# Gated cross-attention and expert block: input load chunks, start-up waits, the tensor-engine step order and the ring of the final expert sum

A Trainium2 kernel in raw Bass, reviewed for correctness before it was run.

## The reference

~~~python
import numpy as np
import jax
import jax.numpy as jnp
def _softmax(x, axis=-1):
    return jax.nn.softmax(x, axis=axis)
def _gelu(x):
    return jax.nn.gelu(x, approximate=True)
def _silu(x):
    return jax.nn.silu(x)
def _sigmoid(x):
    return jax.nn.sigmoid(x)
def _layernorm(x, axis=-1, eps=1e-05):
    m = jnp.mean(x, axis=axis, keepdims=True)
    v = jnp.var(x, axis=axis, keepdims=True)
    return (x - m) / jnp.sqrt(v + eps)
def _scatter_add(tgt, idx, src, axis=0):
    return tgt.at[idx].add(src)
def _segment_sum(src, seg, n):
    return jax.ops.segment_sum(src, seg, n)
kernel_name = 'mk_flamingo_gated_d1_seqx_r8_4ade9b'
def setup_inputs(seed: int=0):
    np.random.seed(seed)
    _w = jnp.asarray
    def _rec_inputs():
        import jax
        import jax.numpy as jnp
        _rk = jax.random.key(seed)
        x = -0.0003929 + 0.9999 * jax.random.normal(jax.random.fold_in(_rk, 1), (64, 128, 128), jnp.float32)
        _lenS = 128 - jax.random.randint(jax.random.fold_in(_rk, 7), (64,), 0, max(1, 128 // 4) + 1, jnp.int32)
        _lenS2 = 77 - jax.random.randint(jax.random.fold_in(_rk, 8), (64,), 0, max(1, 77 // 4) + 1, jnp.int32)
        _ctx_768P = jax.random.normal(jax.random.fold_in(_rk, 11), (64, 16, 96), jnp.float32)
        _ctx_768c = jax.random.dirichlet(jax.random.fold_in(_rk, 511), 0.3 * jnp.ones((16,), jnp.float32), (64, 77))
        _ctx_768t = jnp.einsum('bsk,bkd->bsd', _ctx_768c, _ctx_768P)
        _ctx_768t = _ctx_768t * jax.lax.rsqrt(jnp.mean(jnp.square(_ctx_768t)) + 1e-12) * 0.953939
        ctx_768 = 0.00095986 + 0.999812 * (_ctx_768t + 0.3 * jax.random.normal(jax.random.fold_in(_rk, 611), (64, 77, 96), jnp.float32))
        _validS = jnp.arange(128)[None, :] < _lenS[:, None]
        _validS2 = jnp.arange(77)[None, :] < _lenS2[:, None]
        _causal = jnp.tril(jnp.ones((128, 128), dtype=bool))
        mask_BxS2_bf1 = jnp.ones((64, 77), dtype=bool)
        _g = jax.random.normal(jax.random.fold_in(_rk, 9001), (2, 1), jnp.float32)
        _g = jnp.sign(_g) * jnp.maximum(jnp.abs(_g), 1.0) + (_g == 0) * 1.0
        g_xattn = _g[0]
        g_ffn = _g[1]
        return (x, ctx_768, mask_BxS2_bf1, g_xattn, g_ffn)
    x, ctx_768, mask_BxS2_bf1, g_xattn, g_ffn = _rec_inputs()
    def _L0_xattn_setup():
        import jax, jax.numpy as jnp
        import numpy as np
        DIM = 128
        CTX_DIM = 96
        HEADS = 16
        key = jax.random.key(seed)
        ks = jax.random.split(key, 7)
        B, N, M = (4, 512, 32)
        x = jax.random.normal(ks[0], (B, N, DIM), dtype=jnp.float32)
        context = jax.random.normal(ks[1], (B, M, CTX_DIM), dtype=jnp.float32)
        context_mask = jnp.ones((B, M), dtype=bool)
        s_d = 1.0 / np.sqrt(DIM)
        s_c = 1.0 / np.sqrt(CTX_DIM)
        Wq = jax.random.normal(ks[2], (DIM, DIM), dtype=jnp.float32) * s_d
        Wk = jax.random.normal(ks[3], (CTX_DIM, DIM), dtype=jnp.float32) * s_c
        Wv = jax.random.normal(ks[4], (CTX_DIM, DIM), dtype=jnp.float32) * s_c
        Wo = jax.random.normal(ks[5], (DIM, DIM), dtype=jnp.float32) * s_d
        return {'x': x, 'context': context, 'context_mask': context_mask, 'Wq': Wq, 'Wk': Wk, 'Wv': Wv, 'Wo': Wo}
    _L0_xattn_all = _L0_xattn_setup()
    _L0_xattn_in = {k: v for k, v in _L0_xattn_all.items() if k in ('Wq', 'Wk', 'Wv', 'Wo')}
    del _L0_xattn_all
    def _L0_ffn_setup():
        import jax, jax.numpy as jnp
        import numpy as np
        B, S, H, I, E, K = (2, 256, 128, 256, 8, 2)
        key = jax.random.key(seed)
        k1, k2, k3, k4, k5 = jax.random.split(key, 5)
        scale_h = 1.0 / np.sqrt(H)
        scale_i = 1.0 / np.sqrt(I)
        return {'x': jax.random.normal(k1, (B, S, H), dtype=jnp.float32), 'Wg': jax.random.normal(k2, (H, E), dtype=jnp.float32) * scale_h, 'W11': jax.random.normal(k3, (E, H, I), dtype=jnp.float32) * scale_h, 'W12': jax.random.normal(k4, (E, H, I), dtype=jnp.float32) * scale_h, 'W2': jax.random.normal(k5, (E, I, H), dtype=jnp.float32) * scale_i}
    _L0_ffn_all = _L0_ffn_setup()
    _L0_ffn_in = {k: v for k, v in _L0_ffn_all.items() if k in ('Wg', 'W11', 'W12', 'W2')}
    del _L0_ffn_all
    return {'x': x, 'ctx_768': ctx_768, 'mask_BxS2_bf1': mask_BxS2_bf1, 'g_xattn': g_xattn, 'g_ffn': g_ffn, 'L0_xattn_Wq': _L0_xattn_in['Wq'], 'L0_xattn_Wk': _L0_xattn_in['Wk'], 'L0_xattn_Wv': _L0_xattn_in['Wv'], 'L0_xattn_Wo': _L0_xattn_in['Wo'], 'L0_ffn_Wg': _L0_ffn_in['Wg'], 'L0_ffn_W11': _L0_ffn_in['W11'], 'L0_ffn_W12': _L0_ffn_in['W12'], 'L0_ffn_W2': _L0_ffn_in['W2']}
def reference(x, ctx_768, mask_BxS2_bf1, g_xattn, g_ffn, L0_xattn_Wq, L0_xattn_Wk, L0_xattn_Wv, L0_xattn_Wo, L0_ffn_Wg, L0_ffn_W11, L0_ffn_W12, L0_ffn_W2):
    import jax
    import jax.numpy as jnp
    def _L0_xattn_ref(x, context, context_mask, Wq, Wk, Wv, Wo):
        import jax, jax.numpy as jnp
        import numpy as np
        DIM = 128
        CTX_DIM = 96
        HEADS = 16
        B, N, _ = x.shape
        M = context.shape[1]
        hd = DIM // HEADS
        scale = hd ** (-0.5)
        q = (x @ Wq).reshape(B, N, HEADS, hd).transpose(0, 2, 1, 3)
        k = (context @ Wk).reshape(B, M, HEADS, hd).transpose(0, 2, 1, 3)
        v = (context @ Wv).reshape(B, M, HEADS, hd).transpose(0, 2, 1, 3)
        scores = jnp.einsum('bhid,bhjd->bhij', q, k) * scale
        max_neg = -jnp.finfo(scores.dtype).max
        scores = jnp.where(context_mask[:, None, None, :], scores, max_neg)
        attn = jax.nn.softmax(scores, axis=-1)
        out = jnp.einsum('bhij,bhjd->bhid', attn, v)
        out = out.transpose(0, 2, 1, 3).reshape(B, N, DIM)
        return out @ Wo
    def _L0_ffn_ref(x, Wg, W11, W12, W2):
        import jax, jax.numpy as jnp
        import numpy as np
        B, S, H, I, E, K = (2, 256, 128, 256, 8, 2)
        gate_scores = jax.nn.softmax(x @ Wg, axis=-1)
        topk_scores, topk_idx = jax.lax.top_k(gate_scores, K)
        topk_scores = topk_scores / (topk_scores.sum(-1, keepdims=True) + 1e-08)
        gate = jnp.einsum('bsh,ehi->bsei', x, W11)
        value = jnp.einsum('bsh,ehi->bsei', x, W12)
        fused = gate * jax.nn.sigmoid(gate) * value
        expert_out = jnp.einsum('bsei,eih->bseh', fused, W2)
        gathered = jnp.take_along_axis(expert_out, topk_idx[..., None], axis=2)
        out = jnp.sum(topk_scores[..., None] * gathered, axis=2)
        return out
    x = x + jnp.tanh(g_xattn[0]) * _L0_xattn_ref(_layernorm(x, axis=-1), ctx_768, mask_BxS2_bf1, L0_xattn_Wq, L0_xattn_Wk, L0_xattn_Wv, L0_xattn_Wo)
    x = x + jnp.tanh(g_ffn[0]) * _L0_ffn_ref(_layernorm(x, axis=-1), L0_ffn_Wg, L0_ffn_W11, L0_ffn_W12, L0_ffn_W2)
    return x
_drawn_inputs = setup_inputs
def setup_inputs(seed=0):
    import zlib
    import numpy as np
    out = dict(_drawn_inputs(seed))
    spreads = {}
    factors = {}
    for name, (base, spread) in spreads.items():
        noise = np.random.default_rng([zlib.crc32(name.encode()), seed]).standard_normal(out[name].shape)
        drawn = base * np.exp(spread * noise) if base else spread * noise
        out[name] = jnp.asarray(drawn.astype(out[name].dtype))
    for name, factor in factors.items():
        out[name] = (out[name] * factor).astype(out[name].dtype)
    return out
~~~

## The kernel before

This version passed the check below.

Parts that the change does not touch are left out, as marked.

~~~python
from contextlib import ExitStack
import concourse.bass as bass
from concourse import mybir
P = 128
ALU = mybir.AluOpType
ACT = mybir.ActivationFunctionType
F32 = mybir.dt.float32
BF16 = mybir.dt.bfloat16
U8 = mybir.dt.uint8
AX_X = mybir.AxisListType.X
HEADS = 16
TOPK = 2
U32 = mybir.dt.uint32
I32 = mybir.dt.int32
HD = 8
GROUPS = 4
HPG = HEADS // GROUPS
KA = 64
UNROLL = 4
LN_EPS = 1e-5
GATE_EPS = 1e-8
MASKED = 3.3895313892515355e38
def flamingo_block(nc, x, ctx_in, mask, g_xattn, g_ffn, wq, wk, wv, wo, wg, w11, w12, w2, out):
    NB, T, D = x.shape
    C = ctx_in.shape[1]
    M = mask.shape[1]
    E, _, I = w11.shape
    KB = M - KA
    HPC = 8
    RB = HPC * KB
    NC_A = HEADS // 2
    NC_B = HEADS // HPC
    SW = HPG * M
    VW = HD + 1
    IC = I // P
    NTOK = NB * T
    TILES_PAD = E
    TILES = TOPK * NTOK // P + E
    SCALE = float(HD) ** -0.5
    assert T == P and D == P and HEADS * HD == D and RB <= P and SW <= 512
    with ExitStack() as es:
        def sb(name, shape, dt=F32):
            return es.enter_context(nc.sbuf_tensor(name, shape, dt))
        def sem(name):
            return es.enter_context(nc.semaphore(name))
# ... lines 46 to 56 left out
        SLOTS = NTOK + P
        ROW = D + 4
        expert_in = nc.dram_tensor("expert_in", [E * SLOTS + TILES_PAD * P, ROW], F32, kind="Internal")
        expert_out = nc.dram_tensor("expert_out", [TOPK * NTOK, D], F32, kind="Internal")
        pay = sb("pay", [P, UNROLL, TOPK, ROW])
        PADDING = 1 << 20
        padrow = sb("padrow", [P, ROW])
# ... lines 64 to 71 left out
        tile_i = sb("tile_i", [P, 2, TILES], I32)
        gate_d = sb("gate_d", [P, NB, E])
        gate_s = sb("gate_s", [P, 3, NB])
        gate_w = sb("gate_w", [P, TOPK, NB])
        xe = sb("xe", [P, 8, ROW])
        xeT = sb("xeT", [P, 4, P])
        sg = sb("sg", [P, 2, I])
        w1e = sb("w1e", [P, 2, 2 * I])
        ff = sb("ff", [P, 4, I])
        ye = sb("ye", [P, 4, D])
        to = sb("to", [P, 4, 1], U32)
        no_row = sb("no_row", [P, 1], U32)
        CB = 4
        yk = sb("yk", [P, 2, TOPK, CB, D])
        mask_u8 = sb("mask_u8", [P, NB * M], U8)
        mask_b = sb("mask_b", [P, NB, M], BF16)
        ones_b = sb("ones_b", [P, P], BF16)
        band = sb("band", [P, HEADS])
        khead = sb("khead", [P, HEADS])
        vhead = sb("vhead", [P, 2, HEADS])
        neg_half = sb("neg_half", [P, 2])
        eps = sb("eps", [P, 2])
        ctxT = sb("ctxT", [C, UNROLL, 2 * P])
        xn1 = sb("xn1", [P, 2, D])
        xn2 = sb("xn2", [P, 2, D])
        xt = sb("xt", [P, 2, 2 * P])
        vkq = sb("vkq", [P, 2, 2 * D + M + P])
        kbd = sb("kbd", [P, 2, HEADS, M])
        vbd = sb("vbd", [P, UNROLL, 2, HEADS, VW])
        prob = sb("prob", [P, 2, HEADS * M])
# ... lines 102 to 108 left out
        rstd = sb("rstd", [P, UNROLL, 2])
        lrt = sb("lrt", [P, 2, 3, E])
        m8 = sb("m8", [P, 2, E])
        ix8 = sb("ix8", [P, 2, E], U32)
        pick = sb("pick", [P, 2, TOPK, E], BF16)
        iota_e = sb("iota_e", [P, TOPK, E])
        nextrow = sb("nextrow", [P, E])
        row8 = sb("row8", [P, 2, E])
        prow = sb("prow", [P, 2, TOPK, E])
        dest = sb("dest", [P, 2, TOPK], U32)
        ustri = sb("ustri", [P, P], BF16)
        turn_add = sb("turn_add", [P, TOPK], U32)
        s_x = [sem(f"s_x{i}") for i in range(4)]
        s_w = sem("s_w")
        s_wffn = sem("s_wffn")
        s_mask = sem("s_mask")
        s_ctx = [sem(f"s_ctx{i}") for i in range(UNROLL)]
        s_g = sem("s_g")
        const_pool = sem("const_pool")
        const_dve = sem("const_dve")
        const_act = sem("const_act")
        sc_done = sem("sc_done")
        sub_done = sem("sub_done")
        max_done = sem("max_done")
        exp_done = sem("exp_done")
        vkq_done = sem("vkq_done")
        vkq_copied = sem("vkq_copied")
        pa_done = sem("pa_done")
        pb_done = sem("pb_done")
# ... lines 138 to 163 left out
        s_gate = sem("s_gate")
        xe_in = [sem(f"xe_in{i}") for i in range(8)]
        xe_done = sem("xe_done")
        xe_copied = sem("xe_copied")
        h_done = sem("h_done")
        silu_done = sem("silu_done")
        f_done = sem("f_done")
        w1_copied = sem("w1_copied")
        y_done = sem("y_done")
        y_copied = sem("y_copied")
        to_done = sem("to_done")
        y_out = [sem(f"y_out{i}") for i in range(4)]
        s_y = [sem(f"s_y{i}") for i in range(2)]
        s_sum = sem("s_sum")
        s_out = sem("s_out")
        s_half_sum = sem("s_half_sum")
        bn1_done = sem("bn1_done")
        bn2_done = sem("bn2_done")
        mv_done = sem("mv_done")
        var_done = sem("var_done")
        rstd_done = sem("rstd_done")
        xn1_done = sem("xn1_done")
        xn2_done = sem("xn2_done")
        kbd_done = sem("kbd_done")
        kbd2_done = sem("kbd2_done")
        vbd_done = sem("vbd_done")
        class Plan:
            def __init__(self, total, unroll, first, loop0, loop1, last):
                assert first % unroll == 0 and loop0 % unroll == 0 and loop1 % unroll == 0
                self.total, self.unroll, self.first, self.loop0, self.loop1, self.last = total, unroll, first, loop0, loop1, last
        class Step:
            def __init__(self, plan, j, off, looped):
                self.plan, self.j, self.off, self.looped = plan, j, off, looped
            def has(self, lag):
                return self.looped or 0 <= self.plan.unroll * self.j + self.off + lag < self.plan.total
            def n(self, k):
                return self.j * self.plan.unroll + (self.off + k)
# ... lines 201 to 204 left out
            def turn(self, lag, ring=4):
                return self.j * (self.plan.unroll // ring) + (self.off + lag) // ring
        def run(eng, plan, step, before_loop=lambda: None, turn=lambda j, looped: None):
            u = plan.unroll
            for s in range(plan.first, plan.loop0):
# ... lines 210 to 217 left out
            for s in range(plan.loop1, plan.last + 1):
                if s % u == 0:
                    turn(s // u, False)
                step(Step(plan, s // u, s % u, False))
        FIRST, LOOP0 = -UNROLL, 3 * UNROLL
        attend = Plan(NB, UNROLL, FIRST, LOOP0, NB - 2 * UNROLL, NB + 7)
        experts = Plan(TILES, 8, -8, 8, TILES - 8, TILES + 2)
        LAGS = {
            sc_done: (0,), max_done: (0,), sub_done: (0,), exp_done: (-1,), vkq_done: (2,), vkq_copied: (2,),
            pa_done: (-1,), pb_done: (-1,), pc_done: (-1, -2), pa_copied: (-1,), pb_copied: (-1,), pc_copied: (-1, -2),
            xt_done: (3, -4), xt_copied: (3, -4), pv_done: (-1,), wo_done: (-2, -6), rden_done: (-2,), onorm_done: (-2,),
            x1_done: (-3,), wo_taken: (4, -7), bn1_done: (4,), bn2_done: (-3,), mv_done: (4, -3), var_done: (4, -3),
            rstd_done: (4, -3), xn1_done: (3,), xn2_done: (-4,), pay_done: (-6,), max8_done: (-6,), ix8_done: (-6,),
            m8_kept: (-6,), pick_done: (-6,), row8_done: (-7,), prow_done: (-7,), next_done: (-7,), dest_done: (-8,),
            tok_done: (-8,), kbd_done: (2,), kbd2_done: (2,), vbd_done: (1,),
            xe_done: (2,), xe_copied: (2,), h_done: (0,), silu_done: (0,), f_done: (0,), w1_copied: (1,),
            y_done: (-2,), y_copied: (-2,), to_done: (-2,),
        }
        def need(eng, s, signal, step=0):
            first, last = max(LAGS[signal]), min(LAGS[signal])
            if s.looped:
                eng.wait_ge(signal, s.n(step + first + 1))
                return
            count = min(s.n(step) + first + 1, s.plan.total + first - last)
            if count > 0:
                eng.wait_ge(signal, count)
        def batch(t, s, lag):
            return t[:, bass.ds(s.n(lag), 1)] if s.looped else t[:, s.n(lag):s.n(lag) + 1]
        def rows(t, s, lag):
            return batch(t, s, lag).rearrange("p a d -> p (a d)")
        XC = [0, LOOP0 + 4, 29, 46, NB]
        KBD_DVE = 8
        def spread_keys(eng, s, lo, hi):
            return eng.tensor_tensor(out=kbd[:, s.par(2), lo:hi, :],
                                     in0=vkq[:, s.par(2), 2 * D:2 * D + M].unsqueeze(1).to_broadcast([P, hi - lo, M]),
                                     in1=khead[:, lo:hi].unsqueeze(2).to_broadcast([P, hi - lo, M]), op=ALU.mult)
        with ExitStack() as ps_es:
            def pb(name, shape, dt=F32):
                return ps_es.enter_context(nc.psum_tensor(name, shape, dt))
            ps_s = pb("ps_s", [P, GROUPS, 512])
            ps_ao = pb("ps_ao", [P, 512])
            ps_bw = pb("ps_bw", [P, 512])
            ps_c = pb("ps_c", [P, 512])
            ps_t = pb("ps_t", [P, 512])
            block = ps_es.enter_context(nc.Block())
            @block.sync
            def _(sp):
                for k in range(4):
                    sp.dma_start(x_all[:, XC[k]:XC[k + 1], :],
                                 x[XC[k]:XC[k + 1], :, :].rearrange("b t d -> t b d")).then_inc(s_x[k], 16)
                    if k == 0:
                        for dst, src in ((wk_s[0:C, :], wk), (wv_s[0:C, :], wv), (wq_s[:, :], wq),
                                         (wo_s[:, :], wo), (wg_s[:, :], wg)):
                            sp.dma_start(dst, src).then_inc(s_w, 16)
                sp.dma_start(w1_s[:, :, 0:I], w11.rearrange("e h i -> h e i")).then_inc(s_wffn, 16)
                sp.dma_start(w1_s[:, :, I:2 * I], w12.rearrange("e h i -> h e i")).then_inc(s_wffn, 16)
                for e in range(E):
                    sp.dma_start(w2_s[:, e, :, :], w2[e, :, :].rearrange("(c i) h -> i c h", c=IC)).then_inc(s_wffn, 16)
                sp.wait_ge(s_pad, 2)
                for k in range(TILES_PAD):
                    sp.dma_start(expert_in[E * SLOTS + k * P:E * SLOTS + (k + 1) * P, :], padrow[:, :]).then_inc(s_tail, 16)
            @block.gpsimd
            def _(pool):
# ... lines 281 to 283 left out
                pool.memset(ustri[:, :], 1.0).then_inc(const_pool, 1)
                pool.memset(ones_b[:, :], 1.0).then_inc(const_pool, 1)
                pool.memset(eps[:, :], LN_EPS)
                pool.memset(neg_half[:, :], -0.5).then_inc(const_pool, 1)
# ... lines 288 to 312 left out
                pool.iota(iota_e[:, :, :], pattern=[[0, TOPK], [1, E]], base=0, channel_multiplier=0,
                          allow_small_or_imprecise_dtypes=True).then_inc(const_pool, 1)
                pool.iota(nextrow[:, :], pattern=[[SLOTS, E]], base=0, channel_multiplier=0,
                          allow_small_or_imprecise_dtypes=True).then_inc(const_pool, 1)
                pool.memset(turn_add[:, :], UNROLL * T).then_inc(const_pool, 1)
                pool.memset(padrow[:, 0:D], 0.0).then_inc(s_pad, 1)
                pool.memset(padrow[:, D:ROW].bitcast(U32), PADDING).then_inc(s_pad, 1)
                pool.iota(eoff[:, :], pattern=[[SLOTS, E]], base=0, channel_multiplier=0,
                          allow_small_or_imprecise_dtypes=True).then_inc(s_pad, 1)
                pool.iota(iota_t[:, :], pattern=[[1, TILES]], base=0, channel_multiplier=0,
                          allow_small_or_imprecise_dtypes=True).then_inc(s_pad, 1)
                pool.memset(lower[:, :, :], 1.0).then_inc(s_pad, 1)
                pool.memset(no_row[:, :], 0)
# ... lines 326 to 330 left out
                for r in range(UNROLL):
                    pool.iota(pay[:, r, :, D:D + 1].bitcast(I32), pattern=[[NTOK, TOPK]], base=(r - UNROLL) * T, channel_multiplier=1,
                              allow_small_or_imprecise_dtypes=True).then_inc(const_pool, 1)
                CONSTS = 14 + UNROLL + 5 + UNROLL
                pool.wait_ge(const_pool, CONSTS)
                pool.wait_ge(const_dve, 3)
                def step(s):
                    if s.has(4) or s.has(-3):
                        k = s.slot(0)
                        need(pool, s, mv_done)
                        pool.tensor_tensor(out=vare[:, k, :], in0=mv[:, k, :, 1], in1=eps[:, :], op=ALU.add).then_inc(var_done, 1)
                        need(pool, s, var_done)
                        pool.tensor_tensor(out=rstd[:, k, :], in0=vare[:, k, :], in1=neg_half[:, :],
                                           op=ALU.pow).then_inc(rstd_done, 1)
                    if s.has(-7):
                        k = s.par(-7)
                        need(pool, s, wo_taken)
                        need(pool, s, next_done, -1)
                        pool.tensor_tensor(out=row8[:, k, :], in0=lrt[:, s.par(0), 1, :], in1=nextrow[:, :], op=ALU.add).then_inc(row8_done, 1)
                        need(pool, s, row8_done)
                        pool.tensor_tensor(out=prow[:, k, :, :], in0=pick[:, k, :, :],
                                           in1=row8[:, k, :].unsqueeze(1).to_broadcast([P, TOPK, E]), op=ALU.mult).then_inc(prow_done, 1)
                        need(pool, s, prow_done)
                        pool.tensor_tensor(out=nextrow[:, :], in0=nextrow[:, :], in1=lrt[:, s.par(0), 2, :], op=ALU.add).then_inc(next_done, 1)
                    if s.has(-8):
                        need(pool, s, dest_done)
                        need(pool, s, pay_done, -2)
                        tok = pay[:, s.slot(-8), :, D:D + 1].bitcast(U32).rearrange("p k a -> p (k a)")
                        pool.tensor_tensor(out=tok, in0=tok, in1=turn_add[:, :], op=ALU.add).then_inc(tok_done, 1)
                    if s.has(-6):
                        need(pool, s, max8_done)
# ... lines 362 to 377 left out
                    if s.has(2):
                        need(pool, s, sc_done)
                        need(pool, s, vkq_copied)
                        spread_keys(pool, s, KBD_DVE, HEADS).then_inc(kbd_done, 1)
                run(pool, attend, step)
                for r in range(UNROLL):
                    pool.wait_ge(scat[r], NB // UNROLL * TOPK * 16)
            @block.scalar
            def _(act):
                act.dma_start(mask_u8[:, :], mask.rearrange("b m -> (b m)").unsqueeze(0).to_broadcast([P, NB * M])).then_inc(s_mask, 16)
                act.dma_start(gains[:, 0:1], g_xattn.unsqueeze(0).to_broadcast([P, 1])).then_inc(s_g, 16)
                act.dma_start(gains[:, 1:2], g_ffn.unsqueeze(0).to_broadcast([P, 1])).then_inc(s_g, 16)
                def load_ctx(s, lag):
                    k = s.slot(lag)
# ... lines 392 to 397 left out
                def step(s):
                    if s.has(-1):
                        need(act, s, sub_done, -1)
                        act.activation(prob[:, s.par(-1), :], prob[:, s.par(-1), :], ACT.Exp).then_inc(exp_done, 1)
                    if s.has(2):
                        need(act, s, vkq_done)
                        need(act, s, vbd_done, -1)
                        need(act, s, kbd_done, -2)
                        need(act, s, kbd2_done, -2)
                        act.activation(vkq[:, s.par(2), :], ps_t[:, 0:2 * D + M + P], ACT.Copy).then_inc(vkq_copied, 1)
                    if s.has(-1):
                        need(act, s, pa_done)
# ... lines 410 to 414 left out
                        act.activation(probT[:, 1024:1408], ps_c[:, 0:384], ACT.Copy).then_inc(pc_copied, 1)
                    if s.has(3) or s.has(-4):
                        need(act, s, xt_done)
                        act.activation(xt[:, s.par(0), :], ps_t[:, 0:2 * P], ACT.Copy).then_inc(xt_copied, 1)
                    if s.has(6):
                        need(act, s, vkq_done)
                        load_ctx(s, 6)
                run(act, attend, step)
            @block.tensor
            def _(pe):
                pe.wait_ge(const_pool, 14 + UNROLL + 5)
                pe.wait_ge(s_w, 5 * 16)
                pe.wait_ge(const_dve, 2)
                def step(s):
                    if s.has(0):
                        k = s.par(0)
                        need(pe, s, vkq_copied, -2)
                        need(pe, s, kbd_done, -2)
                        need(pe, s, kbd2_done, -2)
                        need(pe, s, sub_done, -1)
                        qT = vkq[:, k, 2 * D + M:]
                        for g in range(GROUPS):
                            pe.matmul(ps_s[:, g, 0:SW], qT, kbd[:, k, g * HPG:(g + 1) * HPG, :].rearrange("p h m -> p (h m)"),
                                      start=True, stop=False)
                        for g in range(GROUPS):
                            last = pe.matmul(ps_s[:, g, 0:SW], ones_b[0:1, :],
                                             mask_b[0:1, s.n(0), :].unsqueeze(1).to_broadcast([1, HPG, M]) if not s.looped else
                                             mask_b[0:1, bass.ds(s.n(0), 1), :].to_broadcast([1, HPG, M]),
                                             start=False, stop=True)
                        last.then_inc(sc_done, 1)
                    if s.has(2):
                        need(pe, s, xt_copied, -1)
                        c = ctxT[:, s.slot(2), :]
                        pe.wait_ge(s_ctx[s.slot(2)], (s.turn(2) + 1) * 16)
                        pe.matmul(ps_t[:, 0:D], c[:, 0:P], wv_s[0:C, :], start=True, stop=True)
                        pe.matmul(ps_t[:, D:2 * D], c[:, P:2 * P], wv_s[0:C, :], start=True, stop=True)
                        pe.matmul(ps_t[:, 2 * D:2 * D + M], wk_s[0:C, :], c[:, KA:KA + M], start=True, stop=True)
                        pe.matmul(ps_t[:, 2 * D + M:2 * D + M + P], wq_s[:, :], xt[:, 1 - s.par(0), 0:P],
                                  start=True, stop=True).then_inc(vkq_done, 1)
                    if s.has(-1):
                        pr = prob[:, s.par(-1), :]
                        need(pe, s, exp_done)
                        need(pe, s, onorm_done)
                        for c in range(NC_A):
                            dst = (ps_ao, ps_bw)[c // 4]
                            if c == 4:
                                need(pe, s, wo_taken)
                            last = pe.transpose(dst[:, (c % 4) * P:(c % 4 + 1) * P], pr[:, c * P:(c + 1) * P], ident[:, :])
                            if c % 4 == 3:
                                last.then_inc((pa_done, pb_done)[c // 4], 1)
                    if s.has(-1) or s.has(-2):
                        need(pe, s, pc_copied, -1)
# ... lines 467 to 475 left out
                    if s.has(3) or s.has(-4):
                        need(pe, s, vkq_copied)
                        need(pe, s, xt_copied, -1)
                        if s.has(3):
# ... lines 480 to 502 left out
                    if s.has(-2) or s.has(-6):
# ... lines 504 to 511 left out
                        if s.has(-6):
                            need(pe, s, pick_done)
                            for col, lhs in ((D + E, ustri), (D + 2 * E, ones_b)):
                                for k in range(TOPK):
                                    last = pe.matmul(ps_bw[:, col:col + E], lhs[:, :], pick[:, s.par(-6), k, :],
                                                     start=(k == 0), stop=(k == TOPK - 1))
                        last.then_inc(wo_done, 1)
                run(pe, attend, step)
            @block.vector
            def _(dve):
                for t in (ps_ao, ps_bw, ps_c, ps_t):
                    last = dve.memset(t[:, :], 0.0)
                dve.wait_ge(s_mask, 16)
                dve.tensor_scalar(out=mask_b[:, :, :].rearrange("p b m -> p (b m)"), in0=mask_u8[:, :],
                                  scalar1=-1.0, scalar2=MASKED, op0=ALU.add, op1=ALU.mult).then_inc(const_dve, 1)
                dve.memset(mv[:, :, :, :], 1.0).then_inc(const_dve, 1)
                dve.wait_ge(const_pool, 10)
                dve.tensor_scalar(out=khead[:, :], in0=band[:, :], scalar1=SCALE, scalar2=None, op0=ALU.mult).then_inc(const_dve, 1)
                dve.wait_ge(const_dve, 3)
                dve.wait_ge(const_act, 1)
                dve.wait_ge(s_x[0], 16)
                def step(s):
                    if s.has(-2):
                        need(dve, s, pv_done, -1)
                        o = ps_ao[:, 0:HEADS * VW].rearrange("p (h d) -> p h d", d=VW)
                        dve.reciprocal(out=rden[:, s.par(0), :], in_=o[:, :, HD]).then_inc(rden_done, 1)
                        need(dve, s, rden_done)
                        dve.tensor_tensor(out=onorm[:, s.par(-2), :, :], in0=o[:, :, 0:HD],
                                          in1=rden[:, s.par(0), :].unsqueeze(2).to_broadcast([P, HEADS, HD]),
                                          op=ALU.mult).then_inc(onorm_done, 1)
                    if s.has(4):
                        dve.bn_stats(out=bnst[:, s.par(0), 0, :], in_=rows(x_all, s, 4)).then_inc(bn1_done, 1)
                    if s.has(-3):
                        need(dve, s, wo_done, -1)
                        dve.scalar_tensor_tensor(out=rows(x_all, s, -3), in0=ps_bw[:, 0:D], scalar=gains[:, 0:1],
                                                 in1=rows(x_all, s, -3), op0=ALU.mult, op1=ALU.add).then_inc(x1_done, 1)
                    if s.has(-8):
                        need(dve, s, prow_done, -1)
                        if s.looped or s.has(-10):
                            dve.wait_ge(scat[s.slot(-10)], (s.turn(-10) + 1) * (TOPK * 16))
                        with nc.allow_low_precision(reason="one term is not zero, a whole number below 2 ** 24"):
                            dve.tensor_reduce(out=dest[:, s.par(-8), :], in_=prow[:, s.par(-8), :, :], axis=AX_X,
                                              op=ALU.add).then_inc(dest_done, 1)
                    need(dve, s, wo_done, -1)
                    need(dve, s, next_done, -2)
                    need(dve, s, x1_done)
                    dve.tensor_copy(out=lrt[:, s.par(0), :, :].rearrange("p a e -> p (a e)"), in_=ps_bw[:, D:D + 3 * E]).then_inc(wo_taken, 1)
                    if s.has(-3):
                        dve.bn_stats(out=bnst[:, s.par(0), 1, :], in_=rows(x_all, s, -3)).then_inc(bn2_done, 1)
                    if s.has(3):
                        need(dve, s, rstd_done, -1)
# ... lines 563 to 565 left out
                        k = s.slot(-1)
                        dve.tensor_scalar(out=xn1[:, s.par(3), :], in0=rows(x_all, s, 3), scalar1=mv[:, k, 0, 0:1],
                                          scalar2=rstd[:, k, 0:1], op0=ALU.subtract, op1=ALU.mult).then_inc(xn1_done, 1)
                    if s.has(-4):
# ... lines 570 to 577 left out
                    if s.has(-6):
# ... lines 579 to 584 left out
                        if s.looped or s.has(-10):
                            dve.wait_ge(scat[s.slot(-6)], (s.turn(-10) + 1) * (TOPK * 16))
                        k = s.slot(-3)
                        for c in range(TOPK):
# ... lines 589 to 597 left out
                    if s.has(4) or s.has(-3):
                        if not s.has(3) or not s.has(-4):
                            need(dve, s, bn1_done)
                            need(dve, s, bn2_done)
# ... lines 602 to 606 left out
                    if s.has(0):
                        sc = ps_s[:, :, 0:SW].rearrange("p g (h m) -> p g h m", m=M)
                        need(dve, s, sc_done)
                        dve.tensor_reduce(out=smax[:, s.par(0), :].rearrange("p (g h) -> p g h", g=GROUPS), in_=sc, axis=AX_X,
                                          op=ALU.max).then_inc(max_done, 1)
                        need(dve, s, max_done)
                        need(dve, s, pc_done, -1)
                        for lo, hi in ((0, KA), (KA, M)):
                            part = prob[:, s.par(0), HEADS * lo:HEADS * hi].rearrange("p (g h m) -> p g h m", g=GROUPS, h=HPG)
                            top = smax[:, s.par(0), :].rearrange("p (g h) -> p g h", g=GROUPS).unsqueeze(3)
                            last = dve.tensor_tensor(out=part, in0=sc[:, :, :, lo:hi],
                                                     in1=top.to_broadcast([P, GROUPS, HPG, hi - lo]), op=ALU.subtract)
                        last.then_inc(sub_done, 1)
                    if s.has(2):
                        need(dve, s, sc_done)
                        need(dve, s, vkq_copied)
                        spread_keys(dve, s, 0, KBD_DVE).then_inc(kbd2_done, 1)
                def all_x():
                    for k in range(1, 4):
                        dve.wait_ge(s_x[k], 16)
                run(dve, attend, step, all_x)
        with ExitStack() as ps_es:
            def pb2(name, shape, dt=F32):
                return ps_es.enter_context(nc.psum_tensor(name, shape, dt))
            ps_x = pb2("ps_x", [P, 2, 512])
            ps_h = pb2("ps_h", [P, 4, 512])
            ps_y = pb2("ps_y", [P, 2, 512])
            block = ps_es.enter_context(nc.Block())
            def load_table(engine, values, which, lag, j, looped):
                n0 = j * experts.unroll
                first, last = lag, experts.unroll + lag
                if not looped:
                    first, last = max(first, -n0), min(last, TILES - n0)
                values.clear()
                if last > first:
                    cols = tile_i[0:1, which, bass.ds(n0 + first, last - first)] if looped else tile_i[0:1, which, n0 + first:n0 + last]
                    _, loaded = nc.values_load_multi_w_load_instructions(
                        cols, engines=[engine], min_val=0, max_val=(E - 1, E * SLOTS + (TILES_PAD - 1) * P)[which],
                        skip_runtime_bounds_check_because="the vector engine has clamped the experts, and the rows follow from "
                                                          "counts that add up to the tiles")
                    values.update(zip(range(first, last), loaded))
            TAB_TAIL, TAB_GATES, TAB_TILES = 1, 12, 13
            @block.sync
            def _(sp):
                sp.wait_ge(s_tab, TAB_TAIL)
                for e in range(E):
                    row = sp.value_load(eint[0:1, 0, e:e + 1], min_val=e * SLOTS, max_val=e * SLOTS + NTOK)
                    sp.dma_start(expert_in[bass.ds(row, P), :], padrow[:, :]).then_inc(s_tail, 16)
                sp.wait_ge(s_tail, (TILES_PAD + E) * 16)
                sp.wait_ge(s_tab, TAB_TILES)
                row_of = {}
                def step(s):
                    if s.has(3):
                        row = row_of[s.off + 3]
                        need(sp, s, to_done, -3)
                        sp.dma_start(xe[:, s.slot(3, 8), :], expert_in[bass.ds(row, P), :]).then_inc(xe_in[s.slot(3, 8)], 16)
                run(sp, experts, step, turn=lambda j, looped: load_table(mybir.EngineType.SP, row_of, 1, 3, j, looped))
            @block.gpsimd
            def _(pool):
                def step(s):
                    if s.has(-2) or s.has(-3):
                        need(pool, s, to_done, -1)
                    if s.has(-2):
                        need(pool, s, y_copied)
                        pool.tensor_tensor(out=to[:, s.slot(-2), :], in0=xe[:, s.slot(-2, 8), D:D + 1].bitcast(U32), in1=no_row[:, :],
                                           op=ALU.add).then_inc(to_done, 1)
                    if s.has(-3):
                        pool.indirect_dma_start(out=expert_out[:, :], out_offset=bass.IndirectOffsetOnAxis(ap=to[:, s.slot(-3), :], axis=0),
                                                in_=ye[:, s.slot(-3), :], in_offset=None, bounds_check=TOPK * NTOK - 1,
                                                oob_is_err=False).then_inc(y_out[s.slot(-3)], 16)
                run(pool, experts, step)
                for r in range(4):
# ... lines 679 to 720 left out
            def _(dve):
# ... lines 722 to 760 left out
                def step(s):
                    if s.has(1):
                        e = expert_of[s.off + 1]
                        need(dve, s, h_done, -1)
                        dve.tensor_scalar(out=w1e[:, s.par(1), :], in0=w1_s[:, bass.ds(e, 1), :].rearrange("p a n -> p (a n)"),
                                          scalar1=1.0, scalar2=None, op0=ALU.mult).then_inc(w1_copied, 1)
                    if s.has(0):
# ... lines 768 to 771 left out
                    if s.has(-2):
                        if s.looped or s.has(-6):
                            dve.wait_ge(y_out[s.slot(-2)], (s.turn(-6) + 1) * 16)
                        need(dve, s, y_done)
                        dve.tensor_copy(out=ye[:, s.slot(-2), :], in_=ps_y[:, s.par(0), 0:D]).then_inc(y_copied, 1)
                gates()
                dve.wait_ge(s_wffn, (2 + E) * 16)
                run(dve, experts, step, turn=lambda j, looped: load_table(mybir.EngineType.DVE, expert_of, 0, 1, j, looped))
        NCH = NB // CB
        with nc.Block() as block:
            def chunk(t, j):
                return t[:, bass.ds(j * CB, CB), :]
            @block.sync
            def _(sp):
                def load(j, c):
                    for k in range(TOPK):
                        src = expert_out[bass.ds(j * (CB * T) + k * NTOK, CB * T), :].rearrange("(b t) d -> t b d", t=T)
                        sp.dma_start(yk[:, c, k, :, :], src).then_inc(s_y[c], 16)
                for c in range(2):
                    load(c, c)
                with sp.Fori(0, NCH // 2 - 1) as j:
                    for c in range(2):
                        sp.wait_ge(s_sum, j * 2 + (c + 1))
                        load(j * 2 + (2 + c), c)
            @block.scalar
            def _(act):
                with act.Fori(0, NCH) as j:
                    act.wait_ge(s_sum, j + 1)
                    act.dma_start(out[bass.ds(j * CB, CB), :, :].rearrange("b t d -> t b d"), chunk(x_all, j)).then_inc(s_out, 16)
                act.wait_ge(s_out, NCH * 16)
            @block.vector
            def _(dve):
                with dve.Fori(0, NCH // 2) as j:
                    for c in range(2):
                        dve.wait_ge(s_y[c], (j + 1) * (TOPK * 16))
                        def add(b, k, into, base):
                            i = j * (2 * CB) + (c * CB + b)
                            return dve.scalar_tensor_tensor(out=into, in0=yk[:, c, k, b, :], scalar=gate_w[:, k, bass.ds(i, 1)], in1=base,
                                                            op0=ALU.mult, op1=ALU.add)
                        for b in range(CB):
                            xb = chunk(x_all, j * 2 + c)[:, b, :]
                            last = add(b, 0, yk[:, c, 0, b, :], xb)
                        last.then_inc(s_half_sum, 1)
                        dve.wait_ge(s_half_sum, j * 2 + (c + 1))
                        for b in range(CB):
                            last = add(b, 1, chunk(x_all, j * 2 + c)[:, b, :], yk[:, c, 0, b, :])
                        last.then_inc(s_sum, 1)
_INS = ['x', 'ctx_768', 'mask_BxS2_bf1', 'g_xattn', 'g_ffn', 'L0_xattn_Wq', 'L0_xattn_Wk', 'L0_xattn_Wv', 'L0_xattn_Wo',
        'L0_ffn_Wg', 'L0_ffn_W11', 'L0_ffn_W12', 'L0_ffn_W2']
def kernel(**inputs):
    import numpy as np
    import concourse.bacc as bacc
    from concourse.bass_utils import run_bass_kernel_spmd
    nc = bacc.Bacc("TRN2", target_bir_lowering=False, num_devices=1)
    arrays, args = {}, []
    for name in _INS:
        a = np.ascontiguousarray(inputs[name])
        if a.dtype == np.bool_:
# ... lines 830 to 836 left out
        args.append(nc.dram_tensor(f"in_{name}", a.shape, mybir.dt.from_np(a.dtype), kind="ExternalInput").ap())
    shape = arrays["in_x"].shape
    args.append(nc.dram_tensor("out", shape, F32, kind="ExternalOutput").ap())
# ... lines 840 to 843 left out
~~~

## The change

The change aims to shorten the start, the steady state and the tail of the kernel. The first loads of `x` are cut into smaller chunks with one semaphore each, so layer norm can begin once two batches have landed, and the tensor engine waits for one vector-engine constant fewer. Inside each attention step the V/K/Q projections of the batch two ahead are issued before the scores of the current batch, so the scalar engine gets its PSUM copy earlier. The last phase loads expert rows into a ring of four buffers instead of two.

~~~diff
--- before.py
+++ after.py
@@ -80,10 +80,11 @@
         ff = sb("ff", [P, 4, I])
         ye = sb("ye", [P, 4, D])
         to = sb("to", [P, 4, 1], U32)
         no_row = sb("no_row", [P, 1], U32)
+        YR = 4
         CB = 4
-        yk = sb("yk", [P, 2, TOPK, CB, D])
+        yk = sb("yk", [P, YR, TOPK, CB, D])
         mask_u8 = sb("mask_u8", [P, NB * M], U8)
         mask_b = sb("mask_b", [P, NB, M], BF16)
         ones_b = sb("ones_b", [P, P], BF16)
         band = sb("band", [P, HEADS])
@@ -117,9 +118,9 @@
         prow = sb("prow", [P, 2, TOPK, E])
         dest = sb("dest", [P, 2, TOPK], U32)
         ustri = sb("ustri", [P, P], BF16)
         turn_add = sb("turn_add", [P, TOPK], U32)
-        s_x = [sem(f"s_x{i}") for i in range(4)]
+        s_x = [sem(f"s_x{i}") for i in range(6)]
         s_w = sem("s_w")
         s_wffn = sem("s_wffn")
         s_mask = sem("s_mask")
         s_ctx = [sem(f"s_ctx{i}") for i in range(UNROLL)]
@@ -172,9 +173,9 @@
         y_done = sem("y_done")
         y_copied = sem("y_copied")
         to_done = sem("to_done")
         y_out = [sem(f"y_out{i}") for i in range(4)]
-        s_y = [sem(f"s_y{i}") for i in range(2)]
+        s_y = [sem(f"s_y{i}") for i in range(YR)]
         s_sum = sem("s_sum")
         s_out = sem("s_out")
         s_half_sum = sem("s_half_sum")
         bn1_done = sem("bn1_done")
@@ -244,9 +245,10 @@
         def batch(t, s, lag):
             return t[:, bass.ds(s.n(lag), 1)] if s.looped else t[:, s.n(lag):s.n(lag) + 1]
         def rows(t, s, lag):
             return batch(t, s, lag).rearrange("p a d -> p (a d)")
-        XC = [0, LOOP0 + 4, 29, 46, NB]
+        XC = [0, 2, 6, LOOP0 + 4, 29, 46, NB]
+        XN = len(XC) - 1
         KBD_DVE = 8
         def spread_keys(eng, s, lo, hi):
             return eng.tensor_tensor(out=kbd[:, s.par(2), lo:hi, :],
                                      in0=vkq[:, s.par(2), 2 * D:2 * D + M].unsqueeze(1).to_broadcast([P, hi - lo, M]),
@@ -261,9 +263,9 @@
             ps_t = pb("ps_t", [P, 512])
             block = ps_es.enter_context(nc.Block())
             @block.sync
             def _(sp):
-                for k in range(4):
+                for k in range(XN):
                     sp.dma_start(x_all[:, XC[k]:XC[k + 1], :],
                                  x[XC[k]:XC[k + 1], :, :].rearrange("b t d -> t b d")).then_inc(s_x[k], 16)
                     if k == 0:
                         for dst, src in ((wk_s[0:C, :], wk), (wv_s[0:C, :], wv), (wq_s[:, :], wq),
@@ -423,26 +425,10 @@
             @block.tensor
             def _(pe):
                 pe.wait_ge(const_pool, 14 + UNROLL + 5)
                 pe.wait_ge(s_w, 5 * 16)
-                pe.wait_ge(const_dve, 2)
+                pe.wait_ge(const_dve, 1)
                 def step(s):
-                    if s.has(0):
-                        k = s.par(0)
-                        need(pe, s, vkq_copied, -2)
-                        need(pe, s, kbd_done, -2)
-                        need(pe, s, kbd2_done, -2)
-                        need(pe, s, sub_done, -1)
-                        qT = vkq[:, k, 2 * D + M:]
-                        for g in range(GROUPS):
-                            pe.matmul(ps_s[:, g, 0:SW], qT, kbd[:, k, g * HPG:(g + 1) * HPG, :].rearrange("p h m -> p (h m)"),
-                                      start=True, stop=False)
-                        for g in range(GROUPS):
-                            last = pe.matmul(ps_s[:, g, 0:SW], ones_b[0:1, :],
-                                             mask_b[0:1, s.n(0), :].unsqueeze(1).to_broadcast([1, HPG, M]) if not s.looped else
-                                             mask_b[0:1, bass.ds(s.n(0), 1), :].to_broadcast([1, HPG, M]),
-                                             start=False, stop=True)
-                        last.then_inc(sc_done, 1)
                     if s.has(2):
                         need(pe, s, xt_copied, -1)
                         c = ctxT[:, s.slot(2), :]
                         pe.wait_ge(s_ctx[s.slot(2)], (s.turn(2) + 1) * 16)
@@ -450,8 +436,21 @@
                         pe.matmul(ps_t[:, D:2 * D], c[:, P:2 * P], wv_s[0:C, :], start=True, stop=True)
                         pe.matmul(ps_t[:, 2 * D:2 * D + M], wk_s[0:C, :], c[:, KA:KA + M], start=True, stop=True)
                         pe.matmul(ps_t[:, 2 * D + M:2 * D + M + P], wq_s[:, :], xt[:, 1 - s.par(0), 0:P],
                                   start=True, stop=True).then_inc(vkq_done, 1)
+                    if s.has(0):
+                        k = s.par(0)
+                        need(pe, s, vkq_copied, -2)
+                        need(pe, s, kbd_done, -2)
+                        need(pe, s, kbd2_done, -2)
+                        need(pe, s, sub_done, -1)
+                        bias = mask_b[0:1, bass.ds(s.n(0), 1), :] if s.looped else mask_b[0:1, s.n(0):s.n(1), :]
+                        for g in range(GROUPS):
+                            pe.matmul(ps_s[:, g, 0:SW], vkq[:, k, 2 * D + M:],
+                                      kbd[:, k, g * HPG:(g + 1) * HPG, :].rearrange("p h m -> p (h m)"), start=True, stop=False)
+                        for g in range(GROUPS):
+                            last = pe.matmul(ps_s[:, g, 0:SW], ones_b[0:1, :], bias.to_broadcast([1, HPG, M]), start=False, stop=True)
+                        last.then_inc(sc_done, 1)
                     if s.has(-1):
                         pr = prob[:, s.par(-1), :]
                         need(pe, s, exp_done)
                         need(pe, s, onorm_done)
@@ -539,8 +538,10 @@
                         dve.tensor_tensor(out=onorm[:, s.par(-2), :, :], in0=o[:, :, 0:HD],
                                           in1=rden[:, s.par(0), :].unsqueeze(2).to_broadcast([P, HEADS, HD]),
                                           op=ALU.mult).then_inc(onorm_done, 1)
                     if s.has(4):
+                        if not s.looped and s.n(4) in XC[1:3]:
+                            dve.wait_ge(s_x[XC.index(s.n(4))], 16)
                         dve.bn_stats(out=bnst[:, s.par(0), 0, :], in_=rows(x_all, s, 4)).then_inc(bn1_done, 1)
                     if s.has(-3):
                         need(dve, s, wo_done, -1)
                         dve.scalar_tensor_tensor(out=rows(x_all, s, -3), in0=ps_bw[:, 0:D], scalar=gains[:, 0:1],
@@ -621,9 +622,9 @@
                         need(dve, s, sc_done)
                         need(dve, s, vkq_copied)
                         spread_keys(dve, s, 0, KBD_DVE).then_inc(kbd2_done, 1)
                 def all_x():
-                    for k in range(1, 4):
+                    for k in range(3, XN):
                         dve.wait_ge(s_x[k], 16)
                 run(dve, attend, step, all_x)
         with ExitStack() as ps_es:
             def pb2(name, shape, dt=F32):
@@ -786,36 +787,36 @@
                 def load(j, c):
                     for k in range(TOPK):
                         src = expert_out[bass.ds(j * (CB * T) + k * NTOK, CB * T), :].rearrange("(b t) d -> t b d", t=T)
                         sp.dma_start(yk[:, c, k, :, :], src).then_inc(s_y[c], 16)
-                for c in range(2):
+                for c in range(YR):
                     load(c, c)
-                with sp.Fori(0, NCH // 2 - 1) as j:
-                    for c in range(2):
-                        sp.wait_ge(s_sum, j * 2 + (c + 1))
-                        load(j * 2 + (2 + c), c)
+                with sp.Fori(0, NCH // YR - 1) as j:
+                    for c in range(YR):
+                        sp.wait_ge(s_sum, j * YR + (c + 1))
+                        load(j * YR + (YR + c), c)
             @block.scalar
             def _(act):
                 with act.Fori(0, NCH) as j:
                     act.wait_ge(s_sum, j + 1)
                     act.dma_start(out[bass.ds(j * CB, CB), :, :].rearrange("b t d -> t b d"), chunk(x_all, j)).then_inc(s_out, 16)
                 act.wait_ge(s_out, NCH * 16)
             @block.vector
             def _(dve):
-                with dve.Fori(0, NCH // 2) as j:
-                    for c in range(2):
+                with dve.Fori(0, NCH // YR) as j:
+                    for c in range(YR):
                         dve.wait_ge(s_y[c], (j + 1) * (TOPK * 16))
                         def add(b, k, into, base):
-                            i = j * (2 * CB) + (c * CB + b)
+                            i = j * (YR * CB) + (c * CB + b)
                             return dve.scalar_tensor_tensor(out=into, in0=yk[:, c, k, b, :], scalar=gate_w[:, k, bass.ds(i, 1)], in1=base,
                                                             op0=ALU.mult, op1=ALU.add)
                         for b in range(CB):
-                            xb = chunk(x_all, j * 2 + c)[:, b, :]
+                            xb = chunk(x_all, j * YR + c)[:, b, :]
                             last = add(b, 0, yk[:, c, 0, b, :], xb)
                         last.then_inc(s_half_sum, 1)
-                        dve.wait_ge(s_half_sum, j * 2 + (c + 1))
+                        dve.wait_ge(s_half_sum, j * YR + (c + 1))
                         for b in range(CB):
-                            last = add(b, 1, chunk(x_all, j * 2 + c)[:, b, :], yk[:, c, 0, b, :])
+                            last = add(b, 1, chunk(x_all, j * YR + c)[:, b, :], yk[:, c, 0, b, :])
                         last.then_inc(s_sum, 1)
 _INS = ['x', 'ctx_768', 'mask_BxS2_bf1', 'g_xattn', 'g_ffn', 'L0_xattn_Wq', 'L0_xattn_Wk', 'L0_xattn_Wv', 'L0_xattn_Wo',
         'L0_ffn_Wg', 'L0_ffn_W11', 'L0_ffn_W12', 'L0_ffn_W2']
 def kernel(**inputs):
~~~

## The check

The check is the build for the chip, then a run in the instruction-level simulator with its race detector on. The run must end, and the outputs must be finite and agree with the reference within bounds. The ways it can end:

A. it passes
B. a data race: two accesses to the same memory (SBUF, PSUM or DRAM) that nothing orders, a PSUM bank conflict among them
C. a semaphore race: a wait that different increments can meet, or an increment or clear that is not ordered with a wait and can change what the wait sees
D. deadlock or hang: instructions wait on each other for ever, whether the build finds the cycle, the simulator stops, or the run times out
E. NaN or inf turns up in an output or on the way
F. wrong values: finite, but they differ from the reference by more than the check allows
G. a read of memory that was never written or still holds another tile's data, or an access out of bounds
H. the build refuses the kernel: no space, an operand or instruction that the hardware rules do not allow, or a check of the builder such as low-precision accumulation
I. the chip stops the program with an error

## The review, before the run

**Step order on the tensor engine (least trust).** Let σ be the global step. Block `s.has(2)` projects batch σ+2 into `ps_t`. Block `s.has(0)` computes the scores of batch σ from `vkq[:, k, 2 * D + M:]` with `k = s.par(0)`.

`vkq` is declared `[P, 2, 2 * D + M + P]`, so it has two slots, and `par(2)` equals `par(0)`. In step σ the scalar engine runs `act.activation(vkq[:, s.par(2), :], ps_t[:, 0:2 * D + M + P], ACT.Copy)`. This rewrites all 461 columns of the slot, including columns 333 to 460, which hold the Q of batch σ. The write may only land after the score matmuls of step σ have read that Q.

The waits before that copy, with their counts, are:
- `need(act, s, vkq_done)` asks for σ+3, the projection of batch σ+2.
- `need(act, s, vbd_done, -1)` asks for σ+1, which covers the V readers of batch σ.
- `need(act, s, kbd_done, -2)` and `need(act, s, kbd2_done, -2)` ask for σ+1, which covers the K readers of batch σ.
- The exp above it has `need(act, s, sub_done, -1)`, which asks for σ and so covers the scores up to batch σ-1 only.

No wait names `sc_done` for step σ. Before the change the scores stood ahead of the projections in the PE stream, so `vkq_done` of step σ also proved that the Q reads were finished. Now the increment on the last projection can fire before the score matmuls have read that Q. The scalar engine's write and the tensor engine's read of the same slot are unordered.

The first case is σ=0. No exp runs there, because `has(-1)` is false. When `vkq_done` reaches 3 the copy of batch 2 into slot 0 may start, while PE starts four fp32 score matmuls of 308 columns that read slot 0. The overlap is real as well as formal. In later steps exp and scores are both released by the same `sub_done`, and the copy follows the exp, so the order remains a matter of timing.

The pool and vector engines keep `need(..., sc_done)` before `spread_keys`, so `kbd` stays protected. Only Q lost its guard.

**`ps_t` reuse.** The projections wait for `xt_copied` of step σ-1. The scalar engine issues that copy after the `vkq` copy of σ-1, so both earlier PSUM reads are covered. Safe.

**Deadlock from the reorder.** `xt_copied` of σ-1 depends on nothing from PE step σ, so putting this wait ahead of the scores closes no cycle.

**`const_dve` lowered to 1.** The first increment is on `mask_b`, which follows the four PSUM memsets in vector order. PE does not read `mv`. Safe.

**`s_x` chunks.** `XC = [0, 2, 6, 16, 29, 46, 64]`. The vector engine waits `s_x[0]` at the start, `s_x[1]` at `n(4) == 2` (σ=-2) and `s_x[2]` at `n(4) == 6` (σ=2), both outside the loop. `all_x` waits for chunks 3 to 5 before σ=12, where batch 16 is first read. Safe.

**Final ring.** NCH is 16 and YR is 4. Sync preloads chunks 0 to 3, then runs three trips that wait `j * YR + (c + 1)` and load up to chunk 15. The vector engine runs four trips waiting 32, 64, 96 and 128 on each `s_y[c]`. The next load of a slot follows the `s_sum` increment for that slot, so no wait can be met by a later load. `s_half_sum` and the output's `s_sum` waits both count 16, and the gate index runs from 0 to 63. Safe.

**Space and shapes.** `yk` grows from 8 to 16 KiB per partition. The visible large buffers leave ample room under the roughly 208 KiB that the Trainium skill's SBUF page gives as usable. Four more semaphores are minor. `mask_b[0:1, s.n(0):s.n(1), :]` is `[1, 1, M]` and broadcasts as the looped form already did.

**Numerics.** The arithmetic is unchanged. If the race went unreported, Q of batch σ+2 could mix into the scores of batch σ and give finite wrong values.

Chances: A 4%, B 89%, C 1%, D 1%, E 0.5%, F 3%, G 0.5%, H 1%, I 0%.

Forecast: B

## The result

The version failed with a data race.

~~~text
RaceCondition: Single-core race (core 0)
WRITE(vkq) without proper synchronization with prior op READ(vkq) which is PE instruction #19, but this WRITE is only synchronized with PE instructions through #15.
Prior Instruction I-1416 :  PE Matmult out=[dt.float32@ps_s_set+1536:[[2048, 128], [1, 308]]] in=[dt.float32@kbd_set+924:[[2464, 128], [1, 308]], dt.float32@vkq_set+333:[[922, 128], [1, 128]]] start_tensor_calc=True stop_tensor_calc=False tile_size=(128, 128) tile_position=(0, 0) 
Current Instruction I-942 : ACT Activation wait:S[kbd2_done]>=1 out=[dt.float32@vkq_set:[[922, 128], [1, 461]]] in=[dt.float32@ps_t_set:[[512, 128], [1, 461]], 0, 1, 0] func=ActivationFunctionType.Copy  update:S[vkq_copied]++1
~~~

## The repair

A later version passed the same check. Against the failing version:

~~~diff
--- before.py
+++ after.py
@@ -422,40 +422,40 @@
                         need(act, s, vkq_done)
                         load_ctx(s, 6)
                 run(act, attend, step)
             @block.tensor
             def _(pe):
                 pe.wait_ge(const_pool, 14 + UNROLL + 5)
                 pe.wait_ge(s_w, 5 * 16)
                 pe.wait_ge(const_dve, 1)
                 def step(s):
-                    if s.has(2):
-                        need(pe, s, xt_copied, -1)
-                        c = ctxT[:, s.slot(2), :]
-                        pe.wait_ge(s_ctx[s.slot(2)], (s.turn(2) + 1) * 16)
-                        pe.matmul(ps_t[:, 0:D], c[:, 0:P], wv_s[0:C, :], start=True, stop=True)
-                        pe.matmul(ps_t[:, D:2 * D], c[:, P:2 * P], wv_s[0:C, :], start=True, stop=True)
-                        pe.matmul(ps_t[:, 2 * D:2 * D + M], wk_s[0:C, :], c[:, KA:KA + M], start=True, stop=True)
-                        pe.matmul(ps_t[:, 2 * D + M:2 * D + M + P], wq_s[:, :], xt[:, 1 - s.par(0), 0:P],
-                                  start=True, stop=True).then_inc(vkq_done, 1)
                     if s.has(0):
                         k = s.par(0)
                         need(pe, s, vkq_copied, -2)
                         need(pe, s, kbd_done, -2)
                         need(pe, s, kbd2_done, -2)
                         need(pe, s, sub_done, -1)
                         bias = mask_b[0:1, bass.ds(s.n(0), 1), :] if s.looped else mask_b[0:1, s.n(0):s.n(1), :]
                         for g in range(GROUPS):
                             pe.matmul(ps_s[:, g, 0:SW], vkq[:, k, 2 * D + M:],
                                       kbd[:, k, g * HPG:(g + 1) * HPG, :].rearrange("p h m -> p (h m)"), start=True, stop=False)
                         for g in range(GROUPS):
                             last = pe.matmul(ps_s[:, g, 0:SW], ones_b[0:1, :], bias.to_broadcast([1, HPG, M]), start=False, stop=True)
                         last.then_inc(sc_done, 1)
+                    if s.has(2):
+                        need(pe, s, xt_copied, -1)
+                        c = ctxT[:, s.slot(2), :]
+                        pe.wait_ge(s_ctx[s.slot(2)], (s.turn(2) + 1) * 16)
+                        pe.matmul(ps_t[:, 0:D], c[:, 0:P], wv_s[0:C, :], start=True, stop=True)
+                        pe.matmul(ps_t[:, D:2 * D], c[:, P:2 * P], wv_s[0:C, :], start=True, stop=True)
+                        pe.matmul(ps_t[:, 2 * D:2 * D + M], wk_s[0:C, :], c[:, KA:KA + M], start=True, stop=True)
+                        pe.matmul(ps_t[:, 2 * D + M:2 * D + M + P], wq_s[:, :], xt[:, 1 - s.par(0), 0:P],
+                                  start=True, stop=True).then_inc(vkq_done, 1)
                     if s.has(-1):
                         pr = prob[:, s.par(-1), :]
                         need(pe, s, exp_done)
                         need(pe, s, onorm_done)
                         for c in range(NC_A):
                             dst = (ps_ao, ps_bw)[c // 4]
                             if c == 4:
                                 need(pe, s, wo_taken)
                             last = pe.transpose(dst[:, (c % 4) * P:(c % 4 + 1) * P], pr[:, c * P:(c + 1) * P], ident[:, :])
~~~

## Which parts matter

Each of these was run through the same check:

- only the part of the repair at lines 431 to 439 (from `if s.has(2):`) of the failing version: deadlocked ("DeadlockException: Deadlock detected! / simulate(): machine quiescent with 18 timeline(s) still parked — deadlock: /   core 0 I-1386: parked on SemWait { wait: SyncWait { sync_type: semaphore, id: 122, ant_name: Some("vkq_copied"), wait_mode: sem_ge_imm, wait_value: Some(1), wait_reg: None }, receive_overhead_ns: 12 }")
- only the part of the repair at lines 453 to 453 (from `if s.has(-1):`) of the failing version: failed with a data race ("PsumBankConflict: PSUM bank conflict (core 0): Activation READ(ps_t) and the earlier PE WRITE(ps_t) both use PSUM bank 7, partitions 0-31, and nothing orders them: the earlier instruction is PE instruction #9 and engine Activation is only synchronized with PE instructions through #5. Two engines may not access one 2048-byte PSUM bank within the same 32-partition quadrant at the same time, reads included and whether or not their bytes overlap (here partitions 0-127 on PE and 0-127 on Activation): the bank is one single-ported RAM per partition and the har")

## Why

The fault is the new order inside the tensor engine's `step`. The block `if s.has(2):` (the projections of the batch two ahead) now stands before `if s.has(0):` (the scores of the current batch).

`vkq` has two slots, and `par(2)` equals `par(0)`. Within one step the scalar engine's copy `act.activation(vkq[:, s.par(2), :], ps_t[:, 0:2 * D + M + P], ACT.Copy)` overwrites the slot from which the scores read `vkq[:, k, 2 * D + M:]`. The copy waits on `vkq_done`, `vbd_done`, `kbd_done` and `kbd2_done`, and on nothing that the score matmuls of that step raise. In the old order no such wait was needed. The increment of `vkq_done` sits on the last projection, behind the scores in PE order, so it also proved that Q had been read. The move took that proof away.

The message fits the first step with scores, step 0.
- The reported write waits `S[kbd2_done]>=1`. `need(act, s, kbd2_done, -2)` asks for -2 + 2 + 1 = 1 at step 0.
- The read at `vkq_set+333` is Q in slot 0, since 2 * 128 + 77 = 333.
- `kbd_set+924` is 3 * 4 * 77, so the matmul is the one with g = 3.

The PE numbers agree if the left-out block under `s.has(3)` issues one instruction per step. That block then gives #1 at step -3. Step -2 has projections #2 to #5 and then #6. Step -1 has #7 to #10 and then #11. Step 0 has projections #12 to #15 and scores #16 to #19. The write is ordered only through #15, the last projection, and the reported read is #19. The one instruction per step is inferred from this fit.

The repair moves the projection block back behind the scores and changes nothing else. `vkq_done` of a step again follows that step's score reads on the same engine. This is a real ordering, not a silenced check.

The two part-runs do not offer two candidate cures; each is half of one move.
- Deleting the early block alone leaves no projection, so nothing raises `vkq_done`. From step -2 the scalar engine parks at `need(act, s, vkq_done)`, which stands before its copy, so `vkq_copied` stays 0. The instruction in the message waits for `vkq_copied` to reach 1. At step -2 three engines ask for that value: PE under `s.has(3) or s.has(-4)`, and pool and vector before `spread_keys`. The message does not say which one I-1386 is.
- Adding the late block alone runs the projections twice. At step -2 there are no scores, so on the same count the sets are #2 to #5 and #6 to #9. The first set satisfies the scalar engine while the second still writes `ps_t`, which matches "PE instruction #9" and "through #5".

The smaller `XC` chunks, `const_dve` lowered to 1, the rewritten `bias` expression and the ring of `YR` buffers all remain in the passing version. They have nothing to do with the failure.

Another repair would keep the new order and add `need(act, s, sc_done)` before the `vkq` copy (not run). It would hold the copy until the scores finish and so give up the earlier copy. Whether three `vkq` slots would pay is also not settled.

## On a chip

Yes, it could do harm: the Trainium skill's architecture overview says that engines run independently and that unsynchronised access to the same memory is a real hazard, and the code lets the copy and the score matmuls of step 0 start together. Q of batch 2 could then enter the scores of batch 0 and give finite wrong values with no error. Whether the timing would actually produce this on a chip was not run.

## The review in hindsight

The review was right in letter, buffer, pair of engines and first step. The deciding step was to list the count of every wait before the copy and find that "No wait names `sc_done` for step σ." It then asked what `vkq_done` had proved before the move: "Before the change the scores stood ahead of the projections in the PE stream".

Its first case, "copy of batch 2 into slot 0", is the pair in the message. It also separated the protected `kbd`, which keeps its explicit `sc_done` wait, from the unprotected Q. The parts it called safe (the `x` chunks, `const_dve`, the ring) are unchanged in the version that passed. No real flaw shows against the evidence.

## What to carry to other kernels

When blocks on one engine are reordered, list for each semaphore what its increment proved through program order alone, and check which waiters on other engines relied on that. A completion signal on the last instruction of a block proves nothing about the instructions that stand after it in that engine's stream. For a ring buffer, look for a wait by the next writer that covers the last reader of every field in the slot: here the writers of the expanded keys in `kbd` had an explicit `sc_done` wait, and the writer of Q, read by the same matmul, had none.
